# Rescheduling the digit rows, constants and first one-hot rounds of the opening stage, and splitting the late P-row copies between ScalarE and VectorE

A Trainium2 kernel in raw Bass, reviewed for correctness before it was run.

## The reference

~~~python
import numpy as np
import jax
import jax.numpy as jnp
def _softmax(x, axis=-1):
    return jax.nn.softmax(x, axis=axis)
def _gelu(x):
    return jax.nn.gelu(x, approximate=True)
def _silu(x):
    return jax.nn.silu(x)
def _sigmoid(x):
    return jax.nn.sigmoid(x)
def _layernorm(x, axis=-1, eps=1e-05):
    m = jnp.mean(x, axis=axis, keepdims=True)
    v = jnp.var(x, axis=axis, keepdims=True)
    return (x - m) / jnp.sqrt(v + eps)
def _scatter_add(tgt, idx, src, axis=0):
    return tgt.at[idx].add(src)
def _segment_sum(src, seg, n):
    return jax.ops.segment_sum(src, seg, n)
kernel_name = 'mk_gnn_preln_d2_gnn_r8_b9e438'
def setup_inputs(seed: int=0):
    np.random.seed(seed)
    _w = jnp.asarray
    def _rec_inputs():
        import jax
        import jax.numpy as jnp
        _gk = jax.random.key(seed)
        x = -0.000202 + 1 * jax.random.normal(jax.random.fold_in(_gk, 1), (6250, 128), jnp.float32)
        src = jax.random.randint(jax.random.fold_in(_gk, 2), (200000,), 0, 6250, jnp.int32)
        dst = jax.random.randint(jax.random.fold_in(_gk, 3), (200000,), 0, 6250, jnp.int32)
        _o = jnp.argsort(dst, stable=True)
        src = src[_o]
        dst = dst[_o]
        edge_attr_64 = 0.000167468 + 1.0002 * jax.random.normal(jax.random.fold_in(_gk, 11), (200000, 64), jnp.float32)
        return (x, src, dst, edge_attr_64)
    x, src, dst, edge_attr_64 = _rec_inputs()
    def _L0_gnn_setup():
        import jax, jax.numpy as jnp
        import numpy as np
        N_NODES = 6250
        N_EDGES = 100000
        IN_CH = 128
        HEADS = 4
        OUT_CH = 32
        key = jax.random.key(seed)
        k1, k2, k3, k4, k5 = jax.random.split(key, 5)
        x = jax.random.normal(k1, (N_NODES, IN_CH), dtype=jnp.float32)
        edge_index = jax.random.randint(k2, (2, N_EDGES), 0, N_NODES, dtype=jnp.int64)
        W = jax.random.normal(k3, (IN_CH, HEADS * OUT_CH), dtype=jnp.float32) * 0.1
        att = jax.random.normal(k4, (1, HEADS, 2 * OUT_CH), dtype=jnp.float32) * 0.1
        bias = jax.random.normal(k5, (HEADS * OUT_CH,), dtype=jnp.float32) * 0.01
        return {'x': x, 'edge_index': edge_index, 'W': W, 'att': att, 'bias': bias}
    _L0_gnn_all = _L0_gnn_setup()
    _L0_gnn_in = {k: v for k, v in _L0_gnn_all.items() if k in ('W', 'att', 'bias')}
    del _L0_gnn_all
    def _L1_gnn_setup():
        import jax, jax.numpy as jnp
        import numpy as np
        N_NODES = 12500
        NODE_DIM = 128
        EDGE_DIM = 64
        HIDDEN_DIM = 256
        N_EDGES = 80000
        key = jax.random.key(seed)
        k1, k2, k3, k4, k5, k6, k7 = jax.random.split(key, 7)
        x = jax.random.normal(k1, (N_NODES, NODE_DIM), dtype=jnp.float32)
        edge_index = jax.random.randint(k2, (2, N_EDGES), 0, N_NODES, dtype=jnp.int64)
        edge_attr = jax.random.normal(k3, (N_EDGES, EDGE_DIM), dtype=jnp.float32)
        in_dim = 2 * NODE_DIM + EDGE_DIM
        lim1 = 1.0 / np.sqrt(in_dim)
        lim2 = 1.0 / np.sqrt(HIDDEN_DIM)
        W1 = jax.random.uniform(k4, (in_dim, HIDDEN_DIM), minval=-lim1, maxval=lim1, dtype=jnp.float32)
        b1 = jax.random.uniform(k5, (HIDDEN_DIM,), minval=-lim1, maxval=lim1, dtype=jnp.float32)
        W2 = jax.random.uniform(k6, (HIDDEN_DIM, NODE_DIM), minval=-lim2, maxval=lim2, dtype=jnp.float32)
        b2 = jax.random.uniform(k7, (NODE_DIM,), minval=-lim2, maxval=lim2, dtype=jnp.float32)
        return {'x': x, 'edge_index': edge_index, 'edge_attr': edge_attr, 'W1': W1, 'b1': b1, 'W2': W2, 'b2': b2}
    _L1_gnn_all = _L1_gnn_setup()
    _L1_gnn_in = {k: v for k, v in _L1_gnn_all.items() if k in ('W1', 'b1', 'W2', 'b2')}
    del _L1_gnn_all
    return {'x': x, 'src': src, 'dst': dst, 'edge_attr_64': edge_attr_64, 'L0_gnn_W': _L0_gnn_in['W'], 'L0_gnn_att': _L0_gnn_in['att'], 'L0_gnn_bias': _L0_gnn_in['bias'], 'L1_gnn_W1': _L1_gnn_in['W1'], 'L1_gnn_b1': _L1_gnn_in['b1'], 'L1_gnn_W2': _L1_gnn_in['W2'], 'L1_gnn_b2': _L1_gnn_in['b2']}
def reference(x, src, dst, edge_attr_64, L0_gnn_W, L0_gnn_att, L0_gnn_bias, L1_gnn_W1, L1_gnn_b1, L1_gnn_W2, L1_gnn_b2):
    import jax
    import jax.numpy as jnp
    def _L0_gnn_ref(x, edge_index, W, att, bias):
        import jax, jax.numpy as jnp
        import numpy as np
        N_NODES = 6250
        N_EDGES = 100000
        IN_CH = 128
        HEADS = 4
        OUT_CH = 32
        N = x.shape[0]
        E = edge_index.shape[1]
        H, C = (HEADS, OUT_CH)
        h = (x @ W).reshape(N, H, C)
        row, col = (edge_index[0], edge_index[1])
        a_src = att[0, :, :C]
        a_dst = att[0, :, C:]
        s_src = jnp.einsum('nhc,hc->nh', h, a_src)
        s_dst = jnp.einsum('nhc,hc->nh', h, a_dst)
        alpha = jax.nn.leaky_relu(s_src[row] + s_dst[col], negative_slope=0.2)
        seg_max = jax.ops.segment_max(alpha, row, num_segments=N)
        m = jnp.maximum(seg_max, 0.0)
        ex = jnp.exp(alpha - m[row])
        seg_sum = jax.ops.segment_sum(ex, row, num_segments=N)
        deg = jax.ops.segment_sum(jnp.ones((E,), x.dtype), row, num_segments=N)
        denom = seg_sum + (jnp.float32(E) - deg)[:, None] * jnp.exp(-m)
        alpha_n = ex / denom[row]
        msg = alpha_n[:, :, None] * h[col]
        out = jax.ops.segment_sum(msg, col, num_segments=N)
        out = out.reshape(N, H * C) + bias
        return out
    def _L1_gnn_ref(x, edge_index, edge_attr, W1, b1, W2, b2):
        import jax, jax.numpy as jnp
        import numpy as np
        N_NODES = 12500
        NODE_DIM = 128
        EDGE_DIM = 64
        HIDDEN_DIM = 256
        N_EDGES = 80000
        row = edge_index[0]
        col = edge_index[1]
        msg = jnp.concatenate([x[row], x[col], edge_attr], axis=-1)
        h = jax.nn.relu(msg @ W1 + b1)
        msg_out = h @ W2 + b2
        out = jax.ops.segment_sum(msg_out, row, num_segments=x.shape[0])
        return out
    edge_index = jnp.stack([src, dst])
    h = jnp.maximum(_layernorm(x, axis=-1), 0.0)
    x = x + _L0_gnn_ref(h, edge_index, L0_gnn_W, L0_gnn_att, L0_gnn_bias)
    h = jnp.maximum(_layernorm(x, axis=-1), 0.0)
    x = x + _L1_gnn_ref(h, edge_index, edge_attr_64, L1_gnn_W1, L1_gnn_b1, L1_gnn_W2, L1_gnn_b2)
    return x
_drawn_inputs = setup_inputs
def setup_inputs(seed=0):
    import zlib
    import numpy as np
    out = dict(_drawn_inputs(seed))
    spreads = {}
    factors = {'L0_gnn_W': 8.0,
     'L0_gnn_att': 8.0,
     'L0_gnn_bias': 58.971,
     'edge_attr_64': 2.831,
     'L1_gnn_b1': 4.114}
    for name, (base, spread) in spreads.items():
        noise = np.random.default_rng([zlib.crc32(name.encode()), seed]).standard_normal(out[name].shape)
        drawn = base * np.exp(spread * noise) if base else spread * noise
        out[name] = jnp.asarray(drawn.astype(out[name].dtype))
    for name, factor in factors.items():
        out[name] = (out[name] * factor).astype(out[name].dtype)
    return out
~~~

## The kernel before

This version passed the check below.

Parts that the change does not touch are left out, as marked.

~~~python
from contextlib import ExitStack
import concourse.bass as bass
from concourse import mybir
F32 = mybir.dt.float32
BF16 = mybir.dt.bfloat16
I32 = mybir.dt.int32
F16 = mybir.dt.float16
ALU = mybir.AluOpType
ACT = mybir.ActivationFunctionType
X = mybir.AxisListType.X
P = 128
NODES, EDGES = 6250, 200000
D, HEADS, OC, ED, HID = 128, 4, 32, 64, 256
NB = -(-NODES // P)
NODES_P = NB * P
G = 8
GE = G * P
NG = -(-EDGES // GE)
EDGES_P = NG * GE
BLK = P // 2
NBK = NODES_P // BLK
NGS = -(-((EDGES + NBK * (P - 1)) // P) // (2 * G)) * 2
TILES = NGS * G
USED = (EDGES + NBK * (P - 1)) // P
TAIL_U = -(-(USED - (NGS - 1) * G) // 2)
SLOTS = TILES * P
REST = EDGES - (NG - 1) * GE
LAST = [min(P, REST - j * P) for j in range(-(-REST // P))]
EPS = 1e-5
SLOPE = 0.2
F_SD, F_LOW, F_DLOW, F_DHIGH, F_IDX, REC = ED, ED + 4, ED + 5, ED + 6, ED + 7, ED + 8
FILL = 26
ROW_STEP = (NODES_P - P) // FILL
HF = HEADS + 1
QTR, NQ, THREE = 32, NODES_P // 32, 3
HALF_ROW = 32
HG = G // 2
LK = HF * NB
R_FINE, R_DST, R_END, ROWS = NB + 8, NB + 24, 2 * NB + 24, 6
BIG, FAR = 3.0e38, -1.0e30
# ... lines 41 to 73 left out
def build(nc, x, src, dst, src_t, dst_t, ea, W, att, bias, W1, b1, W2, b2, out):
    dram = lambda name, shape, dt: nc.dram_tensor(name, shape, dt).ap()
# ... lines 76 to 85 left out
    with ExitStack() as top:
        def sb(name, shape, dt, ctx=top):
            return ctx.enter_context(nc.sbuf_tensor(name, shape, dt))
        def pb(name, ctx, dt=F32):
            return ctx.enter_context(nc.psum_tensor(name, [P, 2048 // (4 if dt == F32 else 2)], dt))
        def sem(name):
            return top.enter_context(nc.semaphore(name))
# ... lines 93 to 107 left out
        with ExitStack() as edges:
# ... lines 109 to 146 left out
            PRE = G * NB
# ... lines 148 to 171 left out
            with ExitStack() as ctx:
                FOUR, HB = 4, NB + 1
# ... lines 174 to 187 left out
                low_flat = low[:, :, :, :].rearrange("p k s e -> p (k s e)")
                bits = [low_flat[:, k * NG * G:(k + 1) * NG * G].bitcast(I32) for k in range(2)] + [bits_b[:, k, :] for k in range(2)]
                src_p, dst_p = (a[:, :, :].rearrange("p g j -> p (g j)") for a in (src_i, dst_i))
                rows = sb("rows", [P, ROWS, NG * G], BF16, ctx)
                upper_col = sb("upper_col", [P, P], F32, ctx)
                from_dst = sb("from_dst", [P, 2], F32, ctx)
# ... lines 194 to 198 left out
                s_flat, s_attl, s_dstl = sem("flat_sources_loaded"), sem("weights_loaded"), sem("destinations_loaded")
                s_sb, s_fb, s_db = sem("source_digits"), sem("flat_source_digits"), sem("destination_digits")
                s_c, s_wx = sem("const_chain"), sem("wx_ready")
                s_row, s_rowst, s_bn, s_eps = sem("rows_ready"), sem("rows_stored"), sem("l0_stats_ready"), sem("l0_eps_ready")
                s_var, s_std, s_rstd = sem("var_ready"), sem("std_ready"), sem("rstd_ready")
                s_oh1, s_hist = sem("round_onehots_ready"), sem("round_counted")
                s_dig = sem("source_digits_cast")
                s_h, s_t, s_hT, s_mm = sem("h_ready"), sem("h_turned"), sem("hT_ready"), sem("product_ready")
                s_ev, s_flatd = sem("product_moved"), sem("flat_destinations_loaded")
                EARLY = TILES // FILL - NB
                fills = rec_d.rearrange("(p k c) f -> k p (c f)", p=P, c=FILL)
                def fill(eng, k):
                    eng.dma_start(fills[bass.ds(k, 1), :, :].rearrange("o p n -> (o p) n"),
                                  pad[:, :, :].rearrange("p c f -> p (c f)")).then_inc(s_fill, 16)
                block = ctx.enter_context(nc.Block())
                @block.sync
                def _(sp):
                    sp.dma_start(src_i[:, :, :], src_v).then_inc(s_int, 16)
                    sp.dma_start(xs[:, :, :], x.rearrange("(b p) d -> p b d", p=P)).then_inc(s_in, 16)
                    sp.wait_ge(s_pad, 3)
                    for k in range(EARLY):
                        fill(sp, k)
                    def store(it):
                        sp.wait_ge(s_ev, it + 1)
                        sp.dma_start(h_d.rearrange("(b p) d -> b p d", p=P)[bass.ds(it, 1), :, :].rearrange("o p d -> (o p) d"),
                                     xs[:, bass.ds(it, 1), :].rearrange("p o d -> p (o d)")).then_inc(s_hs, 16)
                    sp.wait_ge(s_row, 2)
                    sp.dma_start(rows_d.rearrange("r (p c) -> p r c", p=P), rows[:, :, :]).then_inc(s_rowst, 16)
                    sp.wait_ge(s_rowst, 16)
                    load_group(sp, 0, 0)
                    load_group(sp, 1, 1)
                    with sp.Fori(0, NB) as it:
                        store(it)
                @block.gpsimd
                def _(pool):
                    pool.iota(iota_i[:, :], [[1, P]], base=0, channel_multiplier=0).then_inc(s_iota, 1)
                    pool.iota(part_i[:, :], [[0, 1]], base=0, channel_multiplier=1).then_inc(s_iota, 1)
                    pool.memset(ones[:, :], 1.0).then_inc(s_iota, 1)
                    pool.memset(pad[:, :, :], 0.0).then_inc(s_iota, 1)
                    pool.wait_ge(s_iota, 4)
                    pool.memset(pad[:, :, F_SD:F_SD + HEADS], FAR).then_inc(s_pad, 1)
                    pool.memset(pad[:, :, F_LOW:F_IDX], -1.0).then_inc(s_pad, 1)
                    pool.iota(pad[:, :, F_IDX].bitcast(I32), [[ROW_STEP, FILL]], base=0, channel_multiplier=1).then_inc(s_pad, 1)
                @block.vector
                def _(v):
# ... lines 244 to 251 left out
                    v.tensor_scalar(above[:, :], iota[:, :], part[:, 0:1], None, ALU.is_gt)
                    v.tensor_scalar(upper[:, :], part[:, 0:1], float(BLK), None, ALU.is_ge)
                    v.tensor_scalar(upper_col[:, :], iota[:, :], float(BLK), None, ALU.is_ge)
                    v.tensor_scalar(ident_b[:, :], iota[:, :], part[:, 0:1], None, ALU.is_equal)
                    v.tensor_scalar(not_below[:, :, :], row(iota[:, :], P, HG, P), part[:, 0:1], -3.0, ALU.is_ge, ALU.mult)
# ... lines 257 to 264 left out
                    link(v.tensor_tensor(digit[:, :], part[:, 0:1], st[:, 1, 0:1], ALU.subtract))
                    v.tensor_scalar(in_half[:, :], upper[:, :], -float(BLK), part[:, 0:1], ALU.mult, ALU.add)
                    v.tensor_scalar(upper_col[:, :], upper_col[:, :], upper[:, 0:1], None, ALU.is_equal)
                    v.tensor_scalar(halves[:, 0, :], ones[:, :], upper[:, 0:1], None, ALU.subtract)
# ... lines 269 to 274 left out
                    v.wait_ge(s_int, 16)
                    v.tensor_scalar(bits[0], src_p, P - 1, None, ALU.bitwise_and)
                    v.tensor_scalar(src_p, src_p, 7, None, ALU.arith_shift_right).then_inc(s_sb, 1)
                    v.wait_ge(s_sb, 1)
                    v.tensor_copy(low_src[:, :, :].rearrange("p g j -> p (g j)"), bits[0]).then_inc(s_dig, 1)
                    def onehots(it, par):
                        if not first(it, 2):
                            v.wait_ge(s_hist, it - 1)
                        of = low_src[:, bass.ds(it * FOUR, FOUR), :]
                        v.tensor_tensor(oh_low[:, par, :, :, :], of.unsqueeze(2).to_broadcast([P, FOUR, P, G]),
                                        iota_g[:, :, :].unsqueeze(1).to_broadcast([P, FOUR, P, G]), ALU.is_equal)
                        of = high_two[:, bass.ds(it * FOUR, FOUR), :, :].rearrange("p k j s -> p (k j) s")
                        v.tensor_tensor(oh_high[:, par, :, :, :].rearrange("p k j (a s) -> p (k j) a s", s=2),
                                        of.unsqueeze(2).to_broadcast([P, FOUR * G, HB // 2, 2]),
                                        iota_b[:, 0:HB].rearrange("p (a s) -> p a s", s=2).unsqueeze(1)
                                        .to_broadcast([P, FOUR * G, HB // 2, 2]), ALU.is_equal).then_inc(s_oh1, 1)
                    v.wait_ge(s_dig, 2)
                    onehots(0, 0)
                    onehots(1, 1)
                    v.wait_ge(s_flat, 16)
                    s_of, d_of = flat_i[:, 0, :], flat_i[:, 1, :]
                    v.tensor_scalar(bits[1], s_of, 7, None, ALU.arith_shift_right)
                    v.tensor_scalar(bits[2], s_of, 4, 7, ALU.arith_shift_right, ALU.bitwise_and)
                    v.tensor_scalar(bits[3], s_of, 15, None, ALU.bitwise_and).then_inc(s_fb, 1)
                    v.wait_ge(s_attl, 32)
                    for s in range(2):
                        v.tensor_tensor(wa[:, s, :, :], wx[:, 0:D].rearrange("p (h c) -> p h c", h=HEADS),
                                        attb[:, :, s, :], ALU.mult)
                    link(v.memset(head[:, :, :], 0.0))
                    v.tensor_reduce(wx[:, D:D + 2 * HEADS], wa[:, :, :, :].rearrange("p s h c -> p (s h) c"),
                                    X, ALU.add).then_inc(s_wx, 1)
                    v.wait_ge(s_dstl, 16)
                    v.wait_ge(s_row, 1)
                    v.tensor_scalar(bits[0], dst_p, QTR - 1, None, ALU.bitwise_and)
                    v.tensor_scalar(src_p, dst_p, 5, None, ALU.arith_shift_right).then_inc(s_db, 1)
                    v.wait_ge(s_flatd, 16)
                    v.tensor_scalar(bits[1], d_of, 7, None, ALU.arith_shift_right)
                    v.tensor_scalar(bits[2], s_of, P - 1, None, ALU.bitwise_and)
                    v.tensor_scalar(bits[3], d_of, P - 1, None, ALU.bitwise_and).then_inc(s_fb, 1)
                    v.memset(eps_col[:, :], EPS).then_inc(s_eps, 1)
                    v.wait_ge(s_in, 16)
                    for b in range(NB):
                        v.bn_stats(bn[:, b, :], xs[:, b, :]).then_inc(s_bn, 1)
                    v.wait_ge(s_bn, NB)
                    v.tensor_tensor(pair[:, :, :], bn[:, :, 1:3], bn[:, :, 4:6], ALU.add)
                    link(v.tensor_tensor(st[:, 0, :], bn[:, :, 1], bn[:, :, 4], ALU.subtract))
                    link(v.scalar_tensor_tensor(out=st[:, 1, :], in0=st[:, 0, :], scalar=0.25, in1=st[:, 0, :], op0=ALU.mult, op1=ALU.mult))
                    v.scalar_tensor_tensor(out=st[:, 3, :], in0=pair[:, :, 1], scalar=1.0 / D, in1=st[:, 1, :],
                                           op0=ALU.mult, op1=ALU.add).then_inc(s_var, 1)
                    v.wait_ge(s_std, 1)
                    link(v.reciprocal(st[:, 1, :], st[:, 0, :]))
                    v.scalar_tensor_tensor(out=st[:, 2, :], in0=pair[:, :, 0], scalar=-0.5, in1=st[:, 1, :],
                                           op0=ALU.mult, op1=ALU.mult).then_inc(s_rstd, 1)
                    with v.Fori(1, NB // 2) as i:
                        onehots(i * 2, 0)
                        onehots(i * 2 + 1, 1)
                    onehots(NB - 1, 0)
                    v.wait_ge(s_ld[0], 96)
                    group_digits(v, 0)
                    v.wait_ge(s_row, 3)
                    group_onehots(v, 0, 0)
                    v.wait_ge(s_hist, NB)
                    v.tensor_copy(deg[:, :], cnt[:, PRE:PRE + NB]).then_inc(s_deg, 1)
                    v.wait_ge(s_sum, 3)
                    begin, total = sums[:, 0:NB], sums[:, NB:3 * NB].rearrange("p (s a) -> p a s", s=2)
                    link(v.tensor_scalar(ti[:, 0, :, :], total, float(P - 1), None, ALU.add))
                    link(v.tensor_scalar(ti[:, 1, :, :], ti[:, 0, :, :], P.bit_length() - 1, None, ALU.arith_shift_right))
                    link(v.tensor_copy(per[:, 0, :, :], ti[:, 1, :, :]))
                    link(v.tensor_tensor_scan(flat(1), ones[:, 0:NBK], flat(0), 0.0, ALU.mult, ALU.add))
# ... lines 344 to 354 left out
                def _(pe):
                    def count(it, par):
# ... lines 357 to 363 left out
                        mm.then_inc(s_hist, 1)
                    def step(it, par, last=False):
                        pe.wait_ge(s_h, it + 1)
                        if not first(it):
                            pe.wait_ge(s_hT, it)
                        pe.transpose(tp[:, 0:P], hb[:, :], ident[:, :]).then_inc(s_t, 1)
                        if not last:
                            count(it + 2, par)
                        pe.wait_ge(s_hT, it + 1)
                        if not first(it):
                            pe.wait_ge(s_ev, it)
                        pe.matmul(mp[:, 0:D + 2 * HEADS], hT[:, :], wx[:, :], start=True, stop=True).then_inc(s_mm, 1)
                    count(0, 0)
                    count(1, 1)
                    pe.wait_ge(s_wx, 1)
                    pairs(pe, step, NB - 3)
                    step(NB - 3, 0)
                    pe.wait_ge(s_deg, 1)
                    pe.matmul(sums[:, 0:NB], above[:, :], deg[:, :], start=True, stop=True).then_inc(s_sum, 1)
                    for s in range(2):
                        pe.matmul(sums[:, (1 + s) * NB:(2 + s) * NB], halves[:, s, :], deg[:, :], start=True, stop=True
                                  ).then_inc(s_sum, 1)
                    pe.wait_ge(s_oh, 1)
                    prefixes_counted(pe, 0)
                    step(NB - 2, 1, last=True)
                    step(NB - 1, 0, last=True)
                @block.scalar
                def _(act):
                    act.dma_start(flat_i[:, 0, :], src_t.rearrange("(p c) -> p c", p=P)).then_inc(s_flat, 16)
                    act.dma_start(wx[:, 0:D], W).then_inc(s_attl, 16)
                    act.dma_start(attb[:, :, :, :].rearrange("p h s c -> p (h s c)"),
                                  att.rearrange("o h c -> o (h c)").to_broadcast([P, 2 * HEADS * OC])).then_inc(s_attl, 16)
                    act.dma_start(dst_i[:, :, :], dst_v).then_inc(s_dstl, 16)
                    act.dma_start(flat_i[:, 1, :], dst_t.rearrange("(p c) -> p c", p=P)).then_inc(s_flatd, 16)
                    def digit_rows(k):
                        act.wait_ge(s_fb, k + 1)
                        for r in range(3):
                            ins = act.activation(rows[:, 3 * k + r, :], bits[1 + r], ACT.Copy)
                        ins.then_inc(s_row, 1)
                    meta_of = lambda f: meta[:, :, :, f].rearrange("p g j -> p (g j)")
                    act.wait_ge(s_sb, 1)
                    act.activation(high_two[:, :, :, :].rearrange("p g j s -> p (g j) s"), col(src_p, P, NG * G, 2), ACT.Copy
                                   ).then_inc(s_dig, 1)
                    act.activation(meta_of(0), bits[0], ACT.Copy)
                    digit_rows(0)
                    act.wait_ge(s_db, 1)
                    act.activation(meta_of(1), bits[0], ACT.Copy)
                    act.activation(meta_of(2), src_p, ACT.Copy)
                    digit_rows(1)
                    act.wait_ge(s_eps, 1)
                    act.wait_ge(s_var, 1)
                    act.activation(st[:, 0, :], st[:, 3, :], ACT.Sqrt, bias=eps_col[:, 0:1]).then_inc(s_std, 1)
                    act.wait_ge(s_rstd, 1)
                    def normed(it):
                        act.activation(hb[:, :], xs[:, bass.ds(it, 1), :].rearrange("p o d -> p (o d)"), ACT.Relu,
                                       bias=st[:, 2, bass.ds(it, 1)], scale=st[:, 1, bass.ds(it, 1)]).then_inc(s_h, 1)
                    def step(it, last=False):
                        act.wait_ge(s_t, it + 1)
                        if not first(it):
                            act.wait_ge(s_mm, it)
                        act.activation(hT[:, :], tp[:, 0:P], ACT.Copy).then_inc(s_hT, 1)
                        if not last:
                            normed(it + 1)
                        act.wait_ge(s_mm, it + 1)
                        act.activation(xs[:, bass.ds(it, 1), :].rearrange("p o d -> p (o d)"), mp[:, 0:D], ACT.Copy)
                        act.activation(head[:, bass.ds(it, 1), 0:HEADS].rearrange("p o h -> p (o h)"), mp[:, D:D + HEADS], ACT.Copy)
                        act.activation(tab_sd[:, :, bass.ds(it, 1)].rearrange("p h o -> p (h o)"),
                                       mp[:, D + HEADS:D + 2 * HEADS], ACT.Copy).then_inc(s_ev, 1)
                        fill(act, it + EARLY)
                    act.wait_ge(s_pad, 3)
                    act.activation(digits, iota[:, :], ACT.Copy).then_inc(s_row, 1)
                    normed(0)
                    step(0)
                    with act.Fori(1, NB - 5) as it:
                        step(it)
                    act.wait_ge(s_m2, 2)
                    act.wait_ge(s_ld[0], 96)
                    for s in range(2):
                        step(NB - 5 + s)
                        far = act.activation(low[:, 0, s, :], low_row[:, 0, s, :], ACT.Abs, bias=minus_part[:, 0:1])
                    far.then_inc(s_far, 1)
                    act.wait_ge(s_far, 1)
                    for s in range(2):
                        step(NB - 3 + s)
                        near = act.activation(low[:, 0, s, :], low[:, 0, s, :], ACT.Relu, bias=ones[:, 0:1], scale=-1.0)
                    near.then_inc(s_low, 1)
                    step(NB - 1, last=True)
            with ExitStack() as ctx:
                NBANK, DEEP = G // 2, 4
# ... lines 453 to 493 left out
                def _(act):
                    def lows(g, par):
# ... lines 496 to 500 left out
                        act.activation(low[:, par, :, :], low[:, par, :, :], ACT.Relu, bias=ones[:, 0:1], scale=-1.0).then_inc(s_low, 1)
                    def group(g, at, last=False):
                        if not first(g, DEEP):
                            act.wait_ge(s_sc[at], (g - at) * (4 * G))
# ... lines 505 to 522 left out
                def _(pool):
# ... lines 524 to 533 left out
                    for at in range(DEEP):
                        pool.wait_ge(s_sc[at], 4 * G * NG - (16 * (G - len(LAST)) if at == DEEP - 1 else 0))
                @block.vector
                def _(v):
                    link = Chain(v, s_b)
                    def prepare(g, par):
# ... lines 540 to 542 left out
                        group_digits(v, par)
                    def onehots(g, par):
                        if not first(g, 2):
                            v.wait_ge(s_cnt, g - 1)
                        group_onehots(v, g, par)
                    def table(g, par):
# ... lines 549 to 551 left out
                        prefixes(v, par)
                    def finish(g, at, last=False):
                        par = at % 2
                        for k in range(2):
# ... lines 556 to 606 left out
                def _(pe):
# ... lines 608 to 629 left out
                    def counted(g, par):
                        pe.wait_ge(s_oh, g + 1)
                        pe.wait_ge(s_tab, g)
                        prefixes_counted(pe, par)
                    def group(g, par, last=False):
                        pe.wait_ge(s_hx, g + 1)
                        matched(g, par, 0)
# ... lines 637 to 650 left out
        S = TILES
# ... lines 652 to 663 left out
        with ExitStack() as soft:
            with ExitStack() as ctx:
                CH = 4
                SC = S // CH
                FW = F_IDX - F_SD
# ... lines 669 to 696 left out
                ORDER = [("log", 0), ("log", 1)] + [s for h in range(2, HEADS) for s in (("rest", h - 2), ("log", h))] + [
                    ("rest", HEADS - 2), ("rest", HEADS - 1)]
                LOW, DLOW, DHIGH = F_LOW - F_SD, F_DLOW - F_SD, F_DHIGH - F_SD
# ... lines 700 to 736 left out
                def _(act):
                    act.wait_ge(s_heads, 16 * NB)
                    act.dma_start(hd[:, :, :], head_d[0:SLOTS, :].rearrange("(p c) f -> p c f", p=P)).then_inc(s_hd, 16)
                    for k in range(CH):
# ... lines 741 to 746 left out
                        act.activation(high_two[:, gs, :, :], by_group[:, :, HG:G].unsqueeze(3).to_broadcast([P, SC // G, HG, 2]),
                                       ACT.Copy).then_inc(s_ld, 1)
                    for h in range(HEADS):
                        act.wait_ge(s_mr, h + 1)
# ... lines 751 to 759 left out
                    def weight(h):
                        act.wait_ge(s_fin, ORDER.index(("log", h)) + 1)
                        act.activation(al[:, h, :], al[:, h, :], ACT.Exp).then_inc(s_exp, 1)
                        act.wait_ge(s_exp, HEADS + 2 + h)
                        act.activation(thirds[:, 0, h, :], al[:, h, :], ACT.Copy).then_inc(s_ln, 1)
                    def second(h):
                        act.wait_ge(s_fin, ORDER.index(("rest", h)) + 1)
                        act.activation(thirds[:, 1, h, :], al[:, h, :], ACT.Copy).then_inc(s_mr, 1)
                    for h in range(HEADS + 1):
                        if h < HEADS:
# ... lines 770 to 773 left out
                def _(v):
# ... lines 775 to 780 left out
                    v.wait_ge(s_pi, 1)
                    v.tensor_scalar(rest[:, :], low_in[:, :], last[:, 0:1], None, ALU.is_ge).then_inc(s_ge, 1)
                    v.wait_ge(s_bp, 1)
                    link(v.memset(blk[:, :], 0))
# ... lines 785 to 916 left out
        with ExitStack() as ctx:
            PG = G // 2
            SIZES = (2, 3, 6, 10, 14, 14)
            RING, LAG = 6, 2
            PAIRS = (NB + 1) // 2
            ENDS = [sum(SIZES[:c + 1]) for c in range(len(SIZES))]
            NC = len(SIZES)
# ... lines 924 to 940 left out
            WORDS = THREE * HEADS * QTR * G // 2
# ... lines 942 to 977 left out
            def _(sp):
                def load(g, par):
                    one = bass.ds(g, 1)
                    recs = rec_d.rearrange("(g j p) f -> g p j f", p=P, j=G)[one, :, :, :].rearrange("o p j f -> (o p) j f")
                    if not first(g, 2):
                        sp.wait_ge(s_tp, g - 1)
                    sp.dma_start(ea_in[:, par, :, :], recs[:, :, 0:ED]).then_inc(s_ld[par], 16)
                    if not first(g, 2):
                        sp.wait_ge(s_dist, (g - 1) * 2)
                    sp.dma_start(lrow[ED:P, par, :], low_row_d.rearrange("(g e) -> g e", e=GE)[one, :]
                                 .to_broadcast([BLK, GE])).then_inc(s_lr[par], 16)
                    if not first(g, 2):
                        for u in range(PG):
# ... lines 991 to 995 left out
                sp.dma_start(hh[:, :, :], h_d.rearrange("(b p) d -> p b d", p=P)).then_inc(s_hh, 16)
                sp.dma_start(b1_b[:, :], b1.rearrange("(o f) -> o f", o=1).to_broadcast([P, HID])).then_inc(s_par, 16)
                sp.dma_start(w1[:, :, :], W1[0:2 * D, :].rearrange("(s d) f -> d s f", s=2)).then_inc(s_par, 16)
                sp.dma_start(w2[:, :, :], W2.rearrange("(s p) d -> p s d", p=P)).then_inc(s_w2, 16)
# ... lines 1000 to 1038 left out
            def _(v):
# ... lines 1040 to 1059 left out
                link = Chain(v, s_nc)
                v.memset(eps_col[:, :], EPS).then_inc(s_eps, 1)
                v.wait_ge(s_x, 16)
                v.wait_ge(s_par, 32)
# ... lines 1064 to 1081 left out
                def scales(c):
                    bs = chunk[c]
                    v.wait_ge(s_std, c + 1)
                    link(v.reciprocal(st[:, 1, bs], st[:, 0, bs]))
                    v.scalar_tensor_tensor(out=st[:, 2, bs], in0=mv[:, bs, 0], scalar=-1.0, in1=st[:, 1, bs],
                                           op0=ALU.mult, op1=ALU.mult).then_inc(s_rstd, 1)
                def normalise(c, step):
                    n = SIZES[c]
                    if step == 0:
                        add_messages(c)
                    if step < n:
                        stats(starts[c] + step)
                    if 1 <= step <= n:
                        moments(starts[c] + step - 1)
                    if step == n + 1:
                        scales(c)
                def q_row(b):
                    v.wait_ge(s_pm, b + 1)
                    if b >= RING:
                        v.wait_ge(s_qs[b // 2 % (RING // 2)], 16 * (b // RING))
                    v.tensor_tensor(qrow[:, b % RING, :], hp[b % 4][:, HID:2 * HID], b1_b[:, :], ALU.add).then_inc(s_qm, 1)
                for step in range(SIZES[0] + 2):
                    normalise(0, step)
                for c in range(NC):
                    for i in range(SIZES[c]):
                        if c + 1 < NC:
                            steps = SIZES[c + 1] + 2
                            for step in range(i * steps // SIZES[c], (i + 1) * steps // SIZES[c]):
                                normalise(c + 1, step)
                        if starts[c] + i >= LAG:
                            q_row(starts[c] + i - LAG)
                for b in range(NB - LAG, NB):
                    q_row(b)
# ... lines 1115 to 1118 left out
                def add(g, par, u):
                    if not isinstance(g, int) or g < NGS - 1 or u < TAIL_U:
                        v.wait_ge(s_q[par][u], (g - par) * 16 + 32)
                    else:
                        v.wait_ge(s_hid, (g - 2) * PG + (u + 1))
                    v.wait_ge(s_hp, g * PG + (u + 1))
                    v.tensor_tensor(qg[:, par, 2 * u:2 * u + 2, :], hp[u][:, :].rearrange("p (k f) -> p k f", k=2),
                                    qg[:, par, 2 * u:2 * u + 2, :], ALU.add).then_inc(s_pre, 1)
                def node_blocks(at, n=4):
                    _, bs = nc.values_load_multi_w_load_instructions(
                        blk[HALF_ROW:HALF_ROW + 1, bass.ds(at + 1, n)], engines=(mybir.EngineType.DVE,), min_val=0, max_val=NB - 1,
                        skip_runtime_bounds_check_because="the softmax stage keeps every entry below the number of blocks")
                    return bs
                def collect(g, j, b):
                    v.wait_ge(s_ap, g * PG + (j // 2 + 1))
                    if not (first(g) and j == 0):
                        v.wait_ge(s_agg, g * G + j)
                    to = agg[:, bass.ds(b, 1), :].rearrange("p o f -> p (o f)")
                    v.tensor_tensor(to, to, ap[j // 2 % 2][:, j % 2 * HID:(j % 2 + 1) * HID], ALU.add).then_inc(s_agg, 1)
                def group(g, par, last=False):
                    for u in range(PG):
                        add(g, par, u)
                        sums = [(g, j) if j >= 0 else (g - 1, G + j) for j in (2 * u - 5, 2 * u - 4) if j >= 0 or not first(g)]
                        if u == 2 or u == 0 and not first(g):
                            four = node_blocks(g * G + (2 * u - 5))
# ... lines 1144 to 1162 left out
                group(1, 1)
                with v.Fori(1, NGS // 2 - 1) as i:
                    group(i * 2, 0)
                    group(i * 2 + 1, 1)
                group(NGS - 2, 0)
                group(NGS - 1, 1, last=True)
                for j, b in enumerate(node_blocks(NGS * G - 5) + node_blocks(NGS * G - 1, 1), 3):
                    collect(NGS - 1, j, b)
            @block.scalar
            def _(act):
# ... lines 1173 to 1182 left out
                quads(act, turned_low, NGS)
                act.wait_ge(s_eps, 1)
                act.activation(warm, ones[:, 0:1], ACT.Sqrt)
                act.wait_ge(d_acc, NGS)
                for h in range(2, HEADS):
                    ins = quarters(lambda to, of: act.activation(to, of, ACT.Copy), h)
                ins.then_inc(s_wg, 1)
                act.dma_start(pw[0:ED, :, :], W1[2 * D:2 * D + ED, :].unsqueeze(1).to_broadcast([ED, NBK, HID])).then_inc(s_pw, 16)
                def root(c):
                    act.wait_ge(s_mv, ENDS[c])
                    act.activation(st[:, 0, chunk[c]], mv[:, chunk[c], 1], ACT.Sqrt, bias=eps_col[:, 0:1]).then_inc(s_std, 1)
                def normed(b):
                    if b in starts:
                        act.wait_ge(s_rstd, starts.index(b) + 1)
                    if b >= 2:
                        act.wait_ge(s_t, b - 1)
                    act.activation(hb[:, b % 2, :], x2[:, b, :], ACT.Relu, bias=st[:, 2, b:b + 1], scale=st[:, 1, b:b + 1]).then_inc(s_h, 1)
                def p_rows(b):
                    act.wait_ge(s_pq, b + 1)
                    for k in range(2):
                        half = act.activation(pw[ED:P, 2 * b + k, :], hp[b % 4][k * BLK:(k + 1) * BLK, 0:HID], ACT.Copy)
                    half.then_inc(s_pm, 1)
                root(0)
                normed(0)
                normed(1)
                for b in range(NB):
                    act.wait_ge(s_t, b + 1)
                    if b >= 2:
                        act.wait_ge(s_pq, b - 1)
                    act.activation(hT[:, b % 2, :], tp[b % 2][:, 0:P], ACT.Copy).then_inc(s_hT, 1)
                    if b:
                        p_rows(b - 1)
                    if b + 3 in starts:
                        root(starts.index(b + 3))
                    if b + 2 < NB:
# ... lines 1218 to 1221 left out
                def turned(g, par, k):
                    act.wait_ge(s_tp, g + 1)
                    if k == 0 and not first(g, 2):
                        act.wait_ge(s_hp, (g - 1) * PG)
                    act.activation(mix[0:ED, par, k:G:2, :], tp[par][k * ED:(k + 1) * ED, :].rearrange("p (j e) -> p j e", j=PG),
                                   ACT.Copy).then_inc(s_eaT, 1)
                def distance(g, par, half):
                    if half == 0:
                        act.wait_ge(s_lr[par], (g - par) * 8 + 16)
                    cols = slice(half * HG * P, (half + 1) * HG * P)
                    act.activation(mix[ED:P, par, half * HG:(half + 1) * HG, :].rearrange("p j q -> p (j q)"),
                                   lrow[ED:P, par, cols], ACT.Abs, bias=minus[ED:P, 0, 0:1]).then_inc(s_dist, 1)
                def turned_onehot(g, par, half):
                    act.wait_ge(s_dist, g * 2 + (half + 1))
                    at = mix[ED:P, par, half * HG:(half + 1) * HG, :].rearrange("p j q -> p (j q)")
                    act.activation(at, at, ACT.Relu, bias=one_col[ED:P, 0:1], scale=-1.0).then_inc(s_ohT, 1)
                def group(g, par, last=False):
                    for u in range(PG):
                        if not first(g):
                            act.wait_ge(s_ap, (g - 1) * PG + (u + 1))
                        act.wait_ge(s_pre, g * PG + (u + 1))
                        act.activation(hid[:, u, :, :], qg[:, par, 2 * u:2 * u + 2, :], ACT.Relu).then_inc(s_hid, 1)
                        if not last:
                            if 1 <= u < 3:
                                turned_onehot(g + 1, 1 - par, u - 1)
# ... lines 1247 to 1257 left out
                act.activation(agg[:, NB // 2:NB, :].rearrange("p b (s d) -> p (b s) d", d=P),
                               row(ones[:, :], P, 2 * (NB - NB // 2), P), ACT.Copy, scale=0.0).then_inc(s_az, 1)
                group(0, 0)
                group(1, 1)
# ... lines 1262 to 1267 left out
            def _(pe):
# ... lines 1269 to 1287 left out
                for b in range(NB):
# ... lines 1289 to 1294 left out
                    pe.matmul(hp[b % 4][:, :], hT[:, b % 2, :], w1[:, :, :].rearrange("p s f -> p (s f)"), start=True, stop=True
                              ).then_inc(s_pq, 1)
                def turn(g, par):
                    pe.wait_ge(s_ld[par], (g - par) * 8 + 16)
# ... lines 1299 to 1310 left out
                def hidden(g, par, u, b):
# ... lines 1312 to 1320 left out
                    mm.then_inc(s_hp, 1)
                def summed(g, par, u, begin=False):
                    if u % 2 == 0:
                        pe.wait_ge(s_oh, g * 2 + (u // 2 + 1))
                    if not (begin and u < 2):
                        pe.wait_ge(s_agg, g * G + 2 * (u - 1) if u >= 1 else g * G - 2)
                    pe.wait_ge(s_hid, g * PG + (u + 1))
                    for k in range(2):
                        mm = pe.matmul(ap[u % 2][:, k * HID:(k + 1) * HID], oh[:, par, 2 * u + k, :], hid[:, u, k, :],
                                       start=True, stop=True)
                    mm.then_inc(s_ap, 1)
                def group(g, par, last=False):
                    for u in range(PG):
                        if u % 2 == 0:
# ... lines 1335 to 1358 left out
        with ExitStack() as ctx:
            DEEP = 2
# ... lines 1361 to 1424 left out
def kernel(x, src, dst, edge_attr_64, L0_gnn_W, L0_gnn_att, L0_gnn_bias, L1_gnn_W1, L1_gnn_b1, L1_gnn_W2, L1_gnn_b2):
# ... lines 1426 to 1446 left out
    args = [nc.dram_tensor(n, a.shape, mybir.dt.from_np(a.dtype), kind="ExternalInput").ap() for n, a in arrays.items()]
    out = nc.dram_tensor("out", (NODES, D), F32, kind="ExternalOutput").ap()
# ... lines 1449 to 1452 left out
~~~

## The change

The change shortens the start of the first stage. The second set of digit rows leaves ScalarE's critical path and is written one row at a time inside steps 1 to 3 of the node loop. VectorE goes to the layer-norm statistics sooner, the epsilon constant is set early, and a dummy square root loads its activation table ahead of need. A separate signal for the first metadata copy lets the destination digits start before the source digit rows are finished. In the last normalisation chunk of the second layer, VectorE takes the upper half of each P-row copy so that ScalarE has less to do.

~~~diff
--- before.py
+++ after.py
@@ -221,9 +221,9 @@
                     def store(it):
                         sp.wait_ge(s_ev, it + 1)
                         sp.dma_start(h_d.rearrange("(b p) d -> b p d", p=P)[bass.ds(it, 1), :, :].rearrange("o p d -> (o p) d"),
                                      xs[:, bass.ds(it, 1), :].rearrange("p o d -> p (o d)")).then_inc(s_hs, 16)
-                    sp.wait_ge(s_row, 2)
+                    sp.wait_ge(s_row, 3)
                     sp.dma_start(rows_d.rearrange("r (p c) -> p r c", p=P), rows[:, :, :]).then_inc(s_rowst, 16)
                     sp.wait_ge(s_rowst, 16)
                     load_group(sp, 0, 0)
                     load_group(sp, 1, 1)
@@ -287,15 +287,16 @@
                         v.tensor_tensor(oh_high[:, par, :, :, :].rearrange("p k j (a s) -> p (k j) a s", s=2),
                                         of.unsqueeze(2).to_broadcast([P, FOUR * G, HB // 2, 2]),
                                         iota_b[:, 0:HB].rearrange("p (a s) -> p a s", s=2).unsqueeze(1)
                                         .to_broadcast([P, FOUR * G, HB // 2, 2]), ALU.is_equal).then_inc(s_oh1, 1)
-                    v.wait_ge(s_dig, 2)
-                    onehots(0, 0)
-                    onehots(1, 1)
+                    v.memset(eps_col[:, :], EPS).then_inc(s_eps, 1)
                     v.wait_ge(s_flat, 16)
                     s_of, d_of = flat_i[:, 0, :], flat_i[:, 1, :]
                     v.tensor_scalar(bits[1], s_of, 7, None, ALU.arith_shift_right)
                     v.tensor_scalar(bits[2], s_of, 4, 7, ALU.arith_shift_right, ALU.bitwise_and)
+                    v.wait_ge(s_dig, 2)
+                    onehots(0, 0)
+                    onehots(1, 1)
                     v.tensor_scalar(bits[3], s_of, 15, None, ALU.bitwise_and).then_inc(s_fb, 1)
                     v.wait_ge(s_attl, 32)
                     for s in range(2):
                         v.tensor_tensor(wa[:, s, :, :], wx[:, 0:D].rearrange("p (h c) -> p h c", h=HEADS),
@@ -303,16 +304,11 @@
                     link(v.memset(head[:, :, :], 0.0))
                     v.tensor_reduce(wx[:, D:D + 2 * HEADS], wa[:, :, :, :].rearrange("p s h c -> p (s h) c"),
                                     X, ALU.add).then_inc(s_wx, 1)
                     v.wait_ge(s_dstl, 16)
-                    v.wait_ge(s_row, 1)
+                    v.wait_ge(s_dig, 3)
                     v.tensor_scalar(bits[0], dst_p, QTR - 1, None, ALU.bitwise_and)
                     v.tensor_scalar(src_p, dst_p, 5, None, ALU.arith_shift_right).then_inc(s_db, 1)
-                    v.wait_ge(s_flatd, 16)
-                    v.tensor_scalar(bits[1], d_of, 7, None, ALU.arith_shift_right)
-                    v.tensor_scalar(bits[2], s_of, P - 1, None, ALU.bitwise_and)
-                    v.tensor_scalar(bits[3], d_of, P - 1, None, ALU.bitwise_and).then_inc(s_fb, 1)
-                    v.memset(eps_col[:, :], EPS).then_inc(s_eps, 1)
                     v.wait_ge(s_in, 16)
                     for b in range(NB):
                         v.bn_stats(bn[:, b, :], xs[:, b, :]).then_inc(s_bn, 1)
                     v.wait_ge(s_bn, NB)
@@ -320,13 +316,20 @@
                     link(v.tensor_tensor(st[:, 0, :], bn[:, :, 1], bn[:, :, 4], ALU.subtract))
                     link(v.scalar_tensor_tensor(out=st[:, 1, :], in0=st[:, 0, :], scalar=0.25, in1=st[:, 0, :], op0=ALU.mult, op1=ALU.mult))
                     v.scalar_tensor_tensor(out=st[:, 3, :], in0=pair[:, :, 1], scalar=1.0 / D, in1=st[:, 1, :],
                                            op0=ALU.mult, op1=ALU.add).then_inc(s_var, 1)
+                    v.wait_ge(s_flatd, 16)
+                    v.wait_ge(s_row, 1)
+                    v.tensor_scalar(bits[1], d_of, 7, None, ALU.arith_shift_right)
                     v.wait_ge(s_std, 1)
                     link(v.reciprocal(st[:, 1, :], st[:, 0, :]))
                     v.scalar_tensor_tensor(out=st[:, 2, :], in0=pair[:, :, 0], scalar=-0.5, in1=st[:, 1, :],
                                            op0=ALU.mult, op1=ALU.mult).then_inc(s_rstd, 1)
-                    with v.Fori(1, NB // 2) as i:
+                    onehots(2, 0)
+                    onehots(3, 1)
+                    v.tensor_scalar(bits[2], s_of, P - 1, None, ALU.bitwise_and)
+                    v.tensor_scalar(bits[3], d_of, P - 1, None, ALU.bitwise_and).then_inc(s_fb, 1)
+                    with v.Fori(2, NB // 2) as i:
                         onehots(i * 2, 0)
                         onehots(i * 2 + 1, 1)
                     onehots(NB - 1, 0)
                     v.wait_ge(s_ld[0], 96)
@@ -394,37 +397,43 @@
                     act.dma_start(attb[:, :, :, :].rearrange("p h s c -> p (h s c)"),
                                   att.rearrange("o h c -> o (h c)").to_broadcast([P, 2 * HEADS * OC])).then_inc(s_attl, 16)
                     act.dma_start(dst_i[:, :, :], dst_v).then_inc(s_dstl, 16)
                     act.dma_start(flat_i[:, 1, :], dst_t.rearrange("(p c) -> p c", p=P)).then_inc(s_flatd, 16)
-                    def digit_rows(k):
-                        act.wait_ge(s_fb, k + 1)
-                        for r in range(3):
-                            ins = act.activation(rows[:, 3 * k + r, :], bits[1 + r], ACT.Copy)
-                        ins.then_inc(s_row, 1)
+                    def digit_row(k, r):
+                        return act.activation(rows[:, 3 * k + r, :], bits[1 + r], ACT.Copy)
                     meta_of = lambda f: meta[:, :, :, f].rearrange("p g j -> p (g j)")
                     act.wait_ge(s_sb, 1)
                     act.activation(high_two[:, :, :, :].rearrange("p g j s -> p (g j) s"), col(src_p, P, NG * G, 2), ACT.Copy
                                    ).then_inc(s_dig, 1)
-                    act.activation(meta_of(0), bits[0], ACT.Copy)
-                    digit_rows(0)
+                    act.activation(meta_of(0), bits[0], ACT.Copy).then_inc(s_dig, 1)
+                    act.wait_ge(s_fb, 1)
+                    for r in range(3):
+                        ins = digit_row(0, r)
+                    ins.then_inc(s_row, 1)
                     act.wait_ge(s_db, 1)
                     act.activation(meta_of(1), bits[0], ACT.Copy)
                     act.activation(meta_of(2), src_p, ACT.Copy)
-                    digit_rows(1)
                     act.wait_ge(s_eps, 1)
+                    act.activation(hT[:, 0:1], eps_col[:, 0:1], ACT.Sqrt)
                     act.wait_ge(s_var, 1)
                     act.activation(st[:, 0, :], st[:, 3, :], ACT.Sqrt, bias=eps_col[:, 0:1]).then_inc(s_std, 1)
                     act.wait_ge(s_rstd, 1)
                     def normed(it):
                         act.activation(hb[:, :], xs[:, bass.ds(it, 1), :].rearrange("p o d -> p (o d)"), ACT.Relu,
                                        bias=st[:, 2, bass.ds(it, 1)], scale=st[:, 1, bass.ds(it, 1)]).then_inc(s_h, 1)
-                    def step(it, last=False):
+                    def step(it, last=False, row_of=None):
                         act.wait_ge(s_t, it + 1)
                         if not first(it):
                             act.wait_ge(s_mm, it)
                         act.activation(hT[:, :], tp[:, 0:P], ACT.Copy).then_inc(s_hT, 1)
                         if not last:
                             normed(it + 1)
+                        if row_of == 0:
+                            act.wait_ge(s_fb, 2)
+                        if row_of is not None:
+                            written = digit_row(1, row_of)
+                        if row_of == 2:
+                            written.then_inc(s_row, 1)
                         act.wait_ge(s_mm, it + 1)
                         act.activation(xs[:, bass.ds(it, 1), :].rearrange("p o d -> p (o d)"), mp[:, 0:D], ACT.Copy)
                         act.activation(head[:, bass.ds(it, 1), 0:HEADS].rearrange("p o h -> p (o h)"), mp[:, D:D + HEADS], ACT.Copy)
                         act.activation(tab_sd[:, :, bass.ds(it, 1)].rearrange("p h o -> p (h o)"),
@@ -433,9 +442,11 @@
                     act.wait_ge(s_pad, 3)
                     act.activation(digits, iota[:, :], ACT.Copy).then_inc(s_row, 1)
                     normed(0)
                     step(0)
-                    with act.Fori(1, NB - 5) as it:
+                    for r in range(3):
+                        step(1 + r, row_of=r)
+                    with act.Fori(4, NB - 5) as it:
                         step(it)
                     act.wait_ge(s_m2, 2)
                     act.wait_ge(s_ld[0], 96)
                     for s in range(2):
@@ -1095,8 +1106,11 @@
                         moments(starts[c] + step - 1)
                     if step == n + 1:
                         scales(c)
                 def q_row(b):
+                    if b >= starts[-1]:
+                        v.wait_ge(s_pq, b + 1)
+                        v.tensor_copy(pw[ED:P, 2 * b + 1, :], hp[b % 4][BLK:P, 0:HID])
                     v.wait_ge(s_pm, b + 1)
                     if b >= RING:
                         v.wait_ge(s_qs[b // 2 % (RING // 2)], 16 * (b // RING))
                     v.tensor_tensor(qrow[:, b % RING, :], hp[b % 4][:, HID:2 * HID], b1_b[:, :], ALU.add).then_inc(s_qm, 1)
@@ -1198,9 +1212,9 @@
                         act.wait_ge(s_t, b - 1)
                     act.activation(hb[:, b % 2, :], x2[:, b, :], ACT.Relu, bias=st[:, 2, b:b + 1], scale=st[:, 1, b:b + 1]).then_inc(s_h, 1)
                 def p_rows(b):
                     act.wait_ge(s_pq, b + 1)
-                    for k in range(2):
+                    for k in range(1 if b >= starts[-1] else 2):
                         half = act.activation(pw[ED:P, 2 * b + k, :], hp[b % 4][k * BLK:(k + 1) * BLK, 0:HID], ACT.Copy)
                     half.then_inc(s_pm, 1)
                 root(0)
                 normed(0)
~~~

## The check

The check is the build for the chip, then a run in the instruction-level simulator with its race detector on. The run must end, and the outputs must be finite and agree with the reference within bounds. The ways it can end:

A. it passes
B. a data race: two accesses to the same memory (SBUF, PSUM or DRAM) that nothing orders, a PSUM bank conflict among them
C. a semaphore race: a wait that different increments can meet, or an increment or clear that is not ordered with a wait and can change what the wait sees
D. deadlock or hang: instructions wait on each other for ever, whether the build finds the cycle, the simulator stops, or the run times out
E. NaN or inf turns up in an output or on the way
F. wrong values: finite, but they differ from the reference by more than the check allows
G. a read of memory that was never written or still holds another tile's data, or an access out of bounds
H. the build refuses the kernel: no space, an operand or instruction that the hardware rules do not allow, or a check of the builder such as low-precision accumulation
I. the chip stops the program with an error

## The review, before the run

Sizes: `NB` = 49, `NG * G` = 1568, `starts[-1]` = 35.

**`s_dig`: the place of least trust.** Before, it had two increments: VectorE's `low_src` copy and ScalarE's `high_two` copy. `v.wait_ge(s_dig, 2)` was the full count, so it proved both. Now `act.activation(meta_of(0), bits[0], ACT.Copy).then_inc(s_dig, 1)` adds a third.

- Both ScalarE instructions start from `act.wait_ge(s_sb, 1)`. Nothing makes `meta_of(0)` wait for the `low_src` copy, which is also released by `s_sb`.
- The value 2 can therefore be reached by {`low_src`, `high_two`} or by {`high_two`, `meta_of(0)`}. The second set says nothing about `low_src`.
- `onehots(0, 0)` reads `low_src` directly after that wait. Writer and reader are both on VectorE, but the Trainium skill's VectorE page says program order and the drain do not make a same-engine read-after-write safe. The kernel itself spends `link(...)` and `v.wait_ge(s_sb, 1)` on such pairs.
- By time, `low_src` (1568 elements) should finish well before `high_two` (3136) and then `meta_of(0)` (1568). Values would come out right, but the count does not prove it.
- The later `v.wait_ge(s_dig, 3)` is a full count. It correctly guards the overwrite of `bits[0]` and `src_p`.

**`s_row`.** All increments are ScalarE's and in order: source rows (1), `digits` (2), last destination row in step 3 (3). `sp.wait_ge(s_row, 3)` covers all six rows and the `meta` writes. VectorE's wait for 3 still covers `digits`. Safe.

**`bits[1..3]` reuse.** Second writes follow `v.wait_ge(s_row, 1)`, after ScalarE has read the first values. `s_fb` reaches 2 on the last write, and step 1 waits for 2 before `digit_row(1, 0)`. ScalarE rewrites `low`, which shares storage with `bits[0]` and `bits[1]`, only from step 44 on. Safe.

**Deadlock.** The second `s_fb` needs `onehots(2, 0)` and `onehots(3, 1)`, which need `s_hist` 1 and 2. PE runs `count(0, 0)` and `count(1, 1)` before any step. ScalarE step 1 therefore gets `s_fb` 2, step 3 gives `s_row` 3, and SP loads the groups. ScalarE first needs `s_ld[0]` before step 44. No cycle.

**Trips.** VectorE: rounds 0, 1, 2, 3, then 4 to 47 from `Fori(2, 24)`, then 48. ScalarE: 0, 1 to 3, 4 to 43, 44 to 47, 48. Each index occurs once, so `s_hist`, `s_ev` and the fills keep their totals.

**Warm square root.** It reads `eps_col` after `s_eps`. Its write to `hT[:, 0:1]` precedes step 0's write through `s_std` and `s_rstd`, and PE reads only after `s_hT`. Safe.

**P rows.** For `b >= 35` ScalarE copies partitions 0–63 of `hp[b % 4]` and VectorE copies 64–127. Both are gated by `s_pq` and use the same threshold, so each `pw` half is written once.

The two reads may overlap in one PSUM bank. The skill's PSUM page puts collisions at bank × 32-partition quadrant, and these are different quadrants. A checker that looks at whole banks would object.

`s_qm` follows the VectorE copy. PE must wait on `q_row` before reusing `hp`, and block 48 uses `hp[0]`, the first bank of the edge phase. That should also order PE's reads of `pw`, though the exact wait is in lines not shown.

**Numerics and rules.** The copies are the same values by another engine. VectorE's input and output both start at partition 64. Nothing new is read unwritten.

The rest closes. The partial wait on a semaphore fed by two unordered engines does not, and it comes early in the run.

Chances: A 0.20, B 0.10, C 0.62, D 0.02, E 0.01, F 0.02, G 0.01, H 0.01, I 0.01.

Forecast: C

## The result

The version failed with a semaphore race.

~~~text
SemaphoreRace: DVE (I-164) waits for semaphore $137 source_digits_cast >= 2, which can be met by DVE (I-158) (incremented it to 1), Activation (I-643) (incremented it to 2) and also by Activation (I-643) (incremented it to 2), Activation (I-644) (incremented it to 3): on hardware the wait may pass after either.
~~~

## The repair

A later version passed the same check. Against the failing version:

~~~diff
--- before.py
+++ after.py
@@ -196,19 +196,19 @@
                 oh_high = sb("oh_high", [P, 2, FOUR, G, HB], BF16, ctx)
                 tp, mp = pb("l0_tp", ctx), pb("l0_mp", ctx)
                 s_in, s_int, s_iota = sem("inputs"), sem("ints_loaded"), sem("iota_ready")
                 s_flat, s_attl, s_dstl = sem("flat_sources_loaded"), sem("weights_loaded"), sem("destinations_loaded")
                 s_sb, s_fb, s_db = sem("source_digits"), sem("flat_source_digits"), sem("destination_digits")
                 s_c, s_wx = sem("const_chain"), sem("wx_ready")
                 s_row, s_rowst, s_bn, s_eps = sem("rows_ready"), sem("rows_stored"), sem("l0_stats_ready"), sem("l0_eps_ready")
                 s_var, s_std, s_rstd = sem("var_ready"), sem("std_ready"), sem("rstd_ready")
                 s_oh1, s_hist = sem("round_onehots_ready"), sem("round_counted")
-                s_dig = sem("source_digits_cast")
+                s_dig, s_low0 = sem("source_digits_cast"), sem("source_lows_kept")
                 s_h, s_t, s_hT, s_mm = sem("h_ready"), sem("h_turned"), sem("hT_ready"), sem("product_ready")
                 s_ev, s_flatd = sem("product_moved"), sem("flat_destinations_loaded")
                 EARLY = TILES // FILL - NB
                 fills = rec_d.rearrange("(p k c) f -> k p (c f)", p=P, c=FILL)
                 def fill(eng, k):
                     eng.dma_start(fills[bass.ds(k, 1), :, :].rearrange("o p n -> (o p) n"),
                                   pad[:, :, :].rearrange("p c f -> p (c f)")).then_inc(s_fill, 16)
                 block = ctx.enter_context(nc.Block())
                 @block.sync
@@ -299,19 +299,19 @@
                     v.tensor_scalar(bits[3], s_of, 15, None, ALU.bitwise_and).then_inc(s_fb, 1)
                     v.wait_ge(s_attl, 32)
                     for s in range(2):
                         v.tensor_tensor(wa[:, s, :, :], wx[:, 0:D].rearrange("p (h c) -> p h c", h=HEADS),
                                         attb[:, :, s, :], ALU.mult)
                     link(v.memset(head[:, :, :], 0.0))
                     v.tensor_reduce(wx[:, D:D + 2 * HEADS], wa[:, :, :, :].rearrange("p s h c -> p (s h) c"),
                                     X, ALU.add).then_inc(s_wx, 1)
                     v.wait_ge(s_dstl, 16)
-                    v.wait_ge(s_dig, 3)
+                    v.wait_ge(s_low0, 1)
                     v.tensor_scalar(bits[0], dst_p, QTR - 1, None, ALU.bitwise_and)
                     v.tensor_scalar(src_p, dst_p, 5, None, ALU.arith_shift_right).then_inc(s_db, 1)
                     v.wait_ge(s_in, 16)
                     for b in range(NB):
                         v.bn_stats(bn[:, b, :], xs[:, b, :]).then_inc(s_bn, 1)
                     v.wait_ge(s_bn, NB)
                     v.tensor_tensor(pair[:, :, :], bn[:, :, 1:3], bn[:, :, 4:6], ALU.add)
                     link(v.tensor_tensor(st[:, 0, :], bn[:, :, 1], bn[:, :, 4], ALU.subtract))
                     link(v.scalar_tensor_tensor(out=st[:, 1, :], in0=st[:, 0, :], scalar=0.25, in1=st[:, 0, :], op0=ALU.mult, op1=ALU.mult))
@@ -398,19 +398,19 @@
                                   att.rearrange("o h c -> o (h c)").to_broadcast([P, 2 * HEADS * OC])).then_inc(s_attl, 16)
                     act.dma_start(dst_i[:, :, :], dst_v).then_inc(s_dstl, 16)
                     act.dma_start(flat_i[:, 1, :], dst_t.rearrange("(p c) -> p c", p=P)).then_inc(s_flatd, 16)
                     def digit_row(k, r):
                         return act.activation(rows[:, 3 * k + r, :], bits[1 + r], ACT.Copy)
                     meta_of = lambda f: meta[:, :, :, f].rearrange("p g j -> p (g j)")
                     act.wait_ge(s_sb, 1)
                     act.activation(high_two[:, :, :, :].rearrange("p g j s -> p (g j) s"), col(src_p, P, NG * G, 2), ACT.Copy
                                    ).then_inc(s_dig, 1)
-                    act.activation(meta_of(0), bits[0], ACT.Copy).then_inc(s_dig, 1)
+                    act.activation(meta_of(0), bits[0], ACT.Copy).then_inc(s_low0, 1)
                     act.wait_ge(s_fb, 1)
                     for r in range(3):
                         ins = digit_row(0, r)
                     ins.then_inc(s_row, 1)
                     act.wait_ge(s_db, 1)
                     act.activation(meta_of(1), bits[0], ACT.Copy)
                     act.activation(meta_of(2), src_p, ACT.Copy)
                     act.wait_ge(s_eps, 1)
                     act.activation(hT[:, 0:1], eps_col[:, 0:1], ACT.Sqrt)
~~~

## Which parts matter

Each of these was run through the same check:

- only the part of the repair at lines 205 to 205 (from `s_dig = sem("source_digits_cast")`) of the failing version: failed with a semaphore race, as before
- the repair without its part at lines 308 to 308 (from `v.wait_ge(s_dig, 3)`) of the failing version: deadlocked ("DeadlockException: Deadlock detected! / simulate(): machine quiescent with 57 timeline(s) still parked — deadlock: /   core 0 I-177: parked on SemWait { wait: SyncWait { sync_type: semaphore, id: 137, ant_name: Some("source_digits_cast"), wait_mode: sem_ge_imm, wait_value: Some(3), wait_reg: None }, receive_overhead_ns: 7 }")
- the repair without its part at lines 407 to 407 (from `act.activation(meta_of(0), bits[0], ACT.Copy).then_inc(s_dig, 1)`) of the failing version: failed with a semaphore race, as before

## Why

**The fault.** `s_dig`, named "source_digits_cast", had two increments before the change. VectorE's copy into `low_src` ends with `.then_inc(s_dig, 1)`, and so does ScalarE's copy into `high_two`. With only two in total, `v.wait_ge(s_dig, 2)` could pass only after both.

The change adds a third: `act.activation(meta_of(0), bits[0], ACT.Copy).then_inc(s_dig, 1)`. The wait for 2 stays, so it has become a partial count over two engines.

Both engines are released by `s_sb`, and nothing makes the `meta_of(0)` copy wait for the `low_src` copy. Value 2 can come about in two ways:

- `low_src`, then `high_two`. In the tool's message these are DVE I-158 to 1 and Activation I-643 to 2. This is the order in which the simulated run counted them.
- `high_two`, then `meta_of(0)`, with `low_src` still outstanding. These are Activation I-643 and I-644, the second set in the message.

I-164 is the wait for 2. The code has only one such wait on `s_dig`, and only two ScalarE instructions increment it, so the numbers map without doubt. `high_two` is in both sets, so the wait still proves it. What it no longer proves is `low_src`, which `onehots(0, 0)` reads next.

**The repair.** It gives the `meta_of(0)` copy its own semaphore, `s_low0`, and turns `v.wait_ge(s_dig, 3)` into `v.wait_ge(s_low0, 1)`. `s_dig` is back to two increments and a wait for both.

The new wait still guards the overwrite of `bits[0]` and `src_p`. `s_low0` shows that ScalarE has read `bits[0]`, and the earlier full `s_dig` wait covers the `low_src` and `high_two` reads. The ordering is therefore restored, not only the report silenced.

**What the partial runs decide.**

- The declaration of `s_low0` alone leaves the race, as it changes no increment and no wait.
- Without the change at line 407, `meta_of(0)` still increments `s_dig`, and the same race is reported. Moving this increment is what removes the race.
- Without the change at line 308 the kernel deadlocks. In ScalarE's code the `high_two` copy raises `s_dig` and the `meta_of(0)` copy now raises `s_low0`. VectorE's `low_src` copy raises `s_dig` early in its block, and `v.wait_ge(s_dig, 3)` comes later there. Only two increments exist, so I-177 stays parked on semaphore 137 for 3. It is a count that can never arrive rather than a cycle of waits.

So the two uses of `s_low0` belong together, and the declaration only supplies the name.

**Not involved.** The repair leaves these as they were, and the later version passes: `sp.wait_ge(s_row, 3)`, the moved `eps_col` memset, the warm `Sqrt`, the peeled rounds 2 and 3, `row_of`, and the split of the `pw` copies.

**Not settled.** No run shows `low_src` read stale. Raising the first wait to `v.wait_ge(s_dig, 3)` would also make it a full count; that is not run, and it would hold the first one-hots until the `meta_of(0)` copy is done.

## On a chip

Probably only the checker objects. The Trainium skill's VectorE page measured that a same-engine read-after-write without a semaphore can be stale, but that one intervening VectorE instruction removed it in the cases measured; here the `eps_col` memset and two `tensor_scalar` instructions stand between the `low_src` copy and `onehots(0, 0)`. No chip run is shown, and the semaphore itself no longer proves the order.

## The review in hindsight

The review forecast the right letter for the right reason. The deciding step was listing every increment of `s_dig` and asking which sets reach 2: "{`low_src`, `high_two`} or by {`high_two`, `meta_of(0)`}". The tool's message names the same two sets. The review also separated the partial wait for 2 from the full wait for 3.

One flaw is real. To show that the second set matters, it wrote that `onehots(0, 0)` "reads `low_src` directly after that wait" and set this beside the measured hazard between adjacent VectorE instructions. It did not say that the change itself puts `v.memset(eps_col[:, :], EPS)` and the writes of `bits[1]` and `bits[2]` between the `low_src` copy and the read. The same page reports that one intervening instruction removed the staleness in the cases it measured. This does not touch the forecast, because the checker's rule is about which increments can meet the wait, but it makes the hazard sound closer than the code has it.

Its doubt about the two engines reading different halves of one `hp` bank is closed as far as this check goes: the later version keeps that split and passes.

## What to carry to other kernels

When a change adds an increment to an existing semaphore, recheck every older wait on it. A wait that was the full count may become a partial count that another engine's increments can meet. Give the new event its own semaphore, and move its increment and its wait together: here moving the increment without the wait deadlocked, and moving the wait without the increment left the race.
